# A change to a kernel

A Trainium2 kernel in raw Bass. Each change is traced through the code before it is run; then its result is given, and at the end why.

## The inputs

From the reference program:

~~~python
kernel_name = 'mk_gnn_resnorm_d2_gnn_r32_9b8321'
~~~

The reference program's inputs, by name, type and shape:

~~~text
x: float32 [3125, 128]
src: int32 [103125]
dst: int32 [103125]
edge_type_8: int32 [103125]
edge_weight: float32 [103125]
L0_gnn_conv_w: float32 [3, 128, 128]
L0_gnn_conv_b: float32 [3, 128]
L0_gnn_lin_w: float32 [128, 512]
L0_gnn_lin_b: float32 [128]
L1_gnn_bases: float32 [4, 128, 128]
L1_gnn_w_comp: float32 [8, 4]
~~~

## The kernel

This version passes the check below. Parts that the changes do not touch are left out, as marked.

~~~python
import concourse.bass as bass
from concourse import mybir
from contextlib import ExitStack
def build_program(nc, x, src, dst, etype, eweight, conv_w, conv_b, lin_w, lin_b, bases, w_comp, out):
    fp32, bf16 = mybir.dt.float32, mybir.dt.bfloat16
    i32, u32 = mybir.dt.int32, mybir.dt.uint32
    ALU = mybir.AluOpType
    ACT = mybir.ActivationFunctionType
    AX = mybir.AxisListType
    ds = bass.ds
    P = 128
    N, D = x.shape
    E = src.shape[0]
    LAYERS = conv_w.shape[0]
    RELS, NB = w_comp.shape
    BLK = 125
    NBLK = N // BLK
    ROWL = E // BLK
    TILES = -(-E // P)
    TPB = 33
    BT = 3
    TB = TPB // BT
    AHEAD = 4
    GB = [0, 12, 24, TPB]
    DN = 112
    DH = 13
    SN = N - DN * DH
    NCHK = -(-SN // P)
    LNODES = SN - P * (NCHK - 1)
    LTILES = -(-(LNODES * TPB) // P) + 6
    TS = TPB * (NCHK - 1) + LTILES
    NW = 64
    PG = -(-DH * DN // (2 * P))
    PAIRS = P * PG
    DC = TS + TS % 2
    EC = DC + PAIRS
    QD = DN // 8
    STEP = [QD * j // TPB for j in range(TPB + 1)]
    QA = 8
    DJ = 15
    DLEFT = NBLK - (TPB - DJ)
    KC = QA - (-DLEFT * QD // TPB)
    KR = QA - (-23 * QD // TPB)
    NP3 = 3 * NB
    ND = NB * NBLK
    assert NCHK == DH + 1 and DN == 8 * QD and KC < QD <= KR < QA + QD - 1 and PG <= 6
    PADN = 4095
    assert N == NBLK * BLK and E == ROWL * BLK and 0 < LNODES <= P
    BW = 5
    QW = BW * NBLK
    WIN = 256
    WUSE = WIN - BW
    UB = 5
    NBUK = UB * P
    PADDED = N + (NBUK * BW - N) // BW * (BW - 1)
    SSTEP = 165
    NSMP = E // SSTEP // BLK
    GRP = 4
    GN = GRP * BW
    NGRP = -(-(N // BW) // GRP)
    CH = 480
    GPC = CH // GN
    NCH = -(-N // CH)
    LASTG = NGRP - GPC * (NCH - 1)
    CW = [CH] * (NCH - 1) + [N - CH * (NCH - 1)]
    SW = [CH] * (NCH - 1) + [LASTG * GN]
    COFF = [CH * NBLK * c for c in range(NCH)]
    ADJ = COFF[-1] + NBLK * SW[-1]
    UBT = 4
    NUB = -(-NBLK // UBT)
    LAG = 4
    FIRST = 4
    WN = 40
    WBACK = 18
    LO = [P * j // TPB - WBACK for j in range(TPB)]
    AT = WBACK
    ABOVE = P - WBACK
    SPLIT = (P * BT) * 7 // TPB - WBACK
    HB = 7
    SPILL = LO[TPB - 1] + WN - P
    MAGIC = 12582912.0
    EPS = 1e-5
    BIG = 6 * P
    TAILR = TILES - BIG
    LEFT = E - (TILES - 1) * P
    ctx = ExitStack()
    with ctx:
        def sb(name, shape, dt):
            return ctx.enter_context(nc.sbuf_tensor(name, shape, dt))
        def sem(name):
            return ctx.enter_context(nc.semaphore(name))
        ps = ctx.enter_context(nc.psum_tensor("ps", [P, 8, 512], fp32))
# ... lines 93 to 113 left out
        def carve(byte, cols, dt, size):
            return arena[:, byte // 2:(byte + cols * size) // 2].bitcast(dt)
# ... lines 116 to 121 left out
        EW = UB * WIN
# ... lines 123 to 131 left out
        RAW = 7 * P
# ... lines 133 to 144 left out
        SLOTS = 4
# ... lines 146 to 152 left out
        OHC = 2 * P * GRP * 2
# ... lines 154 to 158 left out
        def after(byte, size):
            return -(-(byte + size) // 32) * 32
        A_DL = after(12544, 4 * TS)
        A_LO = after(A_DL, 4 * TS)
        A_CO = after(A_LO, 4 * PAIRS)
        A_TY = after(A_CO, 4 * NB * DC)
        A_W = after(A_TY, 4 * EC)
        A_LB = after(A_W, 4 * EC)
        A_DST = after(A_LB, 4 * D)
# ... lines 168 to 171 left out
        A_NODE = 73856
        A_INS = 78592
        A_HI = after(A_INS, 4 * PAIRS)
        A_CD = 90112
        A_YT = after(A_CD, 4 * NB * PAIRS)
        A_S0 = A_TY
        A_S1 = after(A_S0, 4 * DN * ND)
        A_CODE = max(115840, after(A_S1, 4 * DN * ND), after(A_YT, 4 * NBLK * D))
        A_CP = after(A_CODE, 4 * PAIRS)
        A_GAT = after(A_CP, 2 * NP3 * PAIRS)
        A_BN = after(A_GAT, 4 * TPB * D)
# ... lines 183 to 194 left out
        RAWD = (A_H2, after(A_H2, 4 * PAIRS), A_RAW2, A_RAW3)
# ... lines 196 to 210 left out
        carry = work[:, 0, :].rearrange("p (b n) -> p b n", b=NB)
        aggf = work[:, 1, :].rearrange("p (b n) -> p b n", b=NB)
        aggD = work[:, 2, 0:NB * DN].rearrange("p (b n) -> p b n", b=NB)
        accN = [ps[:, k, 0:NB * P].rearrange("p (b n) -> p b n", b=NB) for k in range(3)]
        bnst = carve(A_BN, UBT * 8, fp32, 4).rearrange("p (t s) -> p t s", t=UBT)
        mv = carve(A_BN + 128, NBLK * 2, fp32, 4).rearrange("p (t s) -> p t s", s=2)
        rstd = carve(A_BN + 352, NBLK, fp32, 4)
# ... lines 218 to 223 left out
        x1r = carve(0, NCHK * D, fp32, 4).rearrange("p (s d) -> p s d", s=NCHK)
# ... lines 225 to 227 left out
        x1rD = dinv_all[:, 0:DH * D].rearrange("p (s d) -> p s d", s=DH)
        MOVC = 2 * NP3 * NBLK * 2
# ... lines 230 to 233 left out
        CPW = NP3 * 2 * QD
        coefW = ps[:, 4, CP0:CP0 + CPW]
        coefQ = coefW.bitcast(bf16).rearrange("p (g m t) -> p g m t", m=NP3, t=2)
        coefF = coefP.rearrange("p g m t -> p (g m t)").bitcast(fp32)
        maskP = uall[:, 2 * NBLK * D + 1024:2 * NBLK * D + 1024 + 4 * QD * NBLK].rearrange("p (g v t) -> p g v t", v=NBLK, t=2)
        OCTET_BANKS = ((6, 7), (2, 6), (7, 2))
        def octet_bank(k, w):
            return (6, 2)[w] if k % QD == QD - 1 else OCTET_BANKS[k % QD % 3][w]
        MS = 4
        MOVN = MS * BT * NB * WN
        mov = hT[:, 0:MOVN].rearrange("p (s i b w) -> p s i b w", s=MS, i=BT, b=NB)
        basesS = hT[:, MOVN:MOVN + NB * D].rearrange("p (b d) -> p b d", b=NB)
# ... lines 246 to 265 left out
        table_d = nc.dram_tensor("table_scratch", [N, D], fp32, kind="Internal").ap()
        dinv_d = nc.dram_tensor("dinv_scratch", [NBUK * BW], fp32, kind="Internal").ap()
        start_d = nc.dram_tensor("start_scratch", [NBUK * BW], fp32, kind="Internal").ap()
        edge_d = [nc.dram_tensor(f"edge_scratch{a}", [P, TILES], dt, kind="Internal").ap()
                  for a, dt in enumerate((fp32, u32, fp32, fp32, fp32))]
        h_d = [nc.dram_tensor(f"h_scratch{l}", [P, N], fp32, kind="Internal").ap() for l in range(LAYERS)]
        y_d = nc.dram_tensor("first_term_scratch", [N, D], fp32, kind="Internal").ap()
        x1_d = nc.dram_tensor("x1_scratch", [N, D], fp32, kind="Internal").ap()
# ... lines 274 to 346 left out
        s_se = sem("octet_copied")
# ... lines 348 to 350 left out
        s_dv = sem("dense_variance")
# ... lines 352 to 360 left out
        s_fold = sem("chunk_folded")
        s_low = sem("lower_places_taken")
        s_af = sem("chunk_sum_ready")
        s_fin = sem("chunk_transformed")
        s_fv = sem("chunk_variance")
# ... lines 366 to 369 left out
        s_vch = sem("dve_chain")
# ... lines 371 to 397 left out
        NJ = 2 + 8 + NCH + 6
        def cover(j):
            need = min(N, (j + 1) * UBT * BLK)
            return -(-need // CH)
        def blocks_of(j):
            return range(UBT * j, min(NBLK, UBT * (j + 1)))
        def three(a):
            bank = 1 if a < 2 else 5
            return ps[:, bank:bank + 3, 2 * P * (a % 2):2 * P * (a % 2) + 2 * P]
        def agg_bank(l, c):
            return c % 3 if l == 0 else c % 5
        block = ctx.enter_context(nc.Block())
        GC = UBT * BLK
        GW = [min(N, GC * (c + 1)) - GC * c for c in range(NUB)]
        PASSES = 1 + LAYERS + NB
# ... lines 413 to 431 left out
        def general_pool(pool):
            pool.wait_ge(s_x1d, 16 * NUB)
            pool.wait_ge(s_cp, 1)
            nc.gpsimd.iota(g_iota[:, :], pattern=[[1, N]], base=0, channel_multiplier=0, allow_small_or_imprecise_dtypes=True).then_inc(e_io, 1)
            nc.gpsimd.memset(g_rows[:, :], 1.0).then_inc(e_io, 1)
            nc.gpsimd.memset(g_zero[:, :], 0.0).then_inc(e_io, 1)
# ... lines 438 to 450 left out
        def general_act(act):
            act.wait_ge(e_mm, TILES + 1)
            for c in range(NUB):
                ins = nc.scalar.activation(dinv_all[:, GC * c:GC * c + GW[c]], ps[:, c, 0:GW[c]], ACT.Sqrt, bias=onesf[:, 0:1])
                ins.then_inc(e_sq, 1)
            for l in range(LAYERS):
                for c in range(NUB):
                    act.wait_ge(e_min, NUB * l + c + 1)
                    nc.scalar.activation(work[:, 1, 0:GW[c]], work[:, 1, 0:GW[c]], ACT.Exp).then_inc(e_exp, 1)
            for r in range(2):
                act.wait_ge(e_var, r + 1)
                nc.scalar.activation(g_std[0:BLK, 0:NBLK], g_mv[0:BLK, :, 1], ACT.Sqrt, bias=epst[0:BLK, 0:1]).then_inc(e_std, 1)
        def general_dve(dve, link):
            V = nc.vector
# ... lines 465 to 474 left out
            def onehots(p):
                with dve.Fori(0, TILES) as t:
                    dve.wait_ge(e_mm, t + ((TILES + 1) * p + 1))
                    if p > 0:
                        V.tensor_copy(g_idx1[:, 0:1], g_src[:, ds(t, 1)]).then_inc(e_idx, 1)
                    if p <= LAYERS:
                        V.tensor_scalar(g_hot[:, :], g_iota[:, :], g_dst[:, ds(t, 1)], None, ALU.is_equal).then_inc(e_hot, 1)
                    else:
                        co = g_coef[:, ds(t, 1), p - 1 - LAYERS]
                        V.tensor_scalar(g_hot[:, :], g_iota[:, :], g_dst[:, ds(t, 1)], co, ALU.is_equal, ALU.mult).then_inc(e_hot, 1)
                dve.wait_ge(e_mm, (TILES + 1) * (p + 1))
            onehots(0)
# ... lines 487 to 511 left out
            def take(n, j, into):
                b0, nb = blocks_of(j)[0], len(blocks_of(j))
                dve.wait_ge(e_lin, NUB * n + j + 1)
                o = into[0:BLK, b0:b0 + nb, :]
                V.tensor_tensor(o, ps[0:BLK, 7, 0:nb * D].rearrange("p (s d) -> p s d", d=D), o, ALU.add).then_inc(e_lc, 1)
            def norm(r, v):
                for s in range(NBLK):
                    link(V.bn_stats(g_bn[0:BLK, 0:6], v[0:BLK, s, :]))
                    ins = V.bn_aggr(g_mv[0:BLK, s, :], g_bn[0:BLK, 0:6])
                    ins.then_inc(e_var, 1) if s == NBLK - 1 else link(ins)
                dve.wait_ge(e_std, r + 1)
                link(V.reciprocal(g_std[0:BLK, 0:NBLK], g_std[0:BLK, 0:NBLK]))
                for s in range(NBLK):
                    ins = V.tensor_scalar(v[0:BLK, s, :], v[0:BLK, s, :], g_mv[0:BLK, s, 0:1], g_std[0:BLK, s:s + 1], ALU.subtract, ALU.mult)
                    ins.then_inc((e_x1, e_y)[r], 1) if s == NBLK - 1 else link(ins)
# ... lines 527 to 542 left out
        def general_pe(pe):
            T = nc.tensor
            pe.wait_ge(e_io, 3)
            pe.wait_ge(e_ld, 16 * 8)
            def tiles(p):
                with pe.Fori(0, TILES) as t:
                    if p > 0:
                        pe.wait_ge(e_ga[p - 1], t * 16 + 16)
                    pe.wait_ge(e_hot, t + (TILES * p + 1))
                    for c in range(NUB):
                        last = T.matmul(ps[:, c, 0:GW[c]], g_rows[:, :], g_hot[:, GC * c:GC * c + GW[c]],
                                        start=False, stop=False, skip_group_check=True)
                    last.then_inc(e_mm, 1)
            def clear():
                for c in range(NUB):
                    last = T.matmul(ps[:, c, 0:GW[c]], g_zero[:, :], g_iota[:, 0:GW[c]],
                                    start=True, stop=False, skip_group_check=True)
                last.then_inc(e_mm, 1)
# ... lines 561 to 599 left out
        def _(sp):
# ... lines 601 to 628 left out
            with nc.allow_non_contiguous_dma(reason="a word per node"):
                for w in range(2):
                    for h in range(4):
                        sp.dma_start(wposf[32 * h:32 * h + 32, w, 0:G1], many[w, h]).then_inc(s_stl, 16)
                    for h in range(3):
                        sp.dma_start(wposf[32 * h:32 * h + 32, w, G1:PG], some[w, h]).then_inc(s_stl, 16)
            sp.wait_ge(s_ev, NJ)
            sp.wait_ge(s_tot, 2)
# ... lines 637 to 654 left out
            for j in range(NUB):
                b0, b1 = blocks_of(j)[0], blocks_of(j)[-1] + 1
                sp.wait_ge(s_x1, j + 1)
                sp.dma_start(x1_d[b0 * BLK:b1 * BLK, :].rearrange("(s p) d -> p s d", p=BLK), xb[0:BLK, b0:b1, :]).then_inc(s_x1d, 16)
            sp.dma_start(basesS[:, :, :], bases.rearrange("b i o -> i b o")).then_inc(s_bas, 16)
            FULL = P * (NCHK - 1)
            out_v = out[0:FULL, :].rearrange("(s p) d -> s p d", p=P)
            sp.wait_ge(s_flag, 1)
            covered = sp.value_load(flag[0:1, 0:1], min_val=0, max_val=1)
            with sp.If(covered == 1):
                sp.wait_ge(s_x1d, 16 * NUB)
                sp.dma_start(x1r[:, 0:NCHK - 1, :], x1_d[0:FULL, :].rearrange("(s p) d -> p s d", p=P)).then_inc(s_x1r, 16)
                sp.dma_start(x1r[0:LNODES, NCHK - 1, :], x1_d[FULL:SN, :]).then_inc(s_x1r, 16)
                sp.dma_start(x1rD[0:DN], x1_d[SN:N, :].rearrange("(s p) d -> p s d", p=DN)).then_inc(s_x1r, 16)
                sp.wait_ge(s_y, 1)
                sp.dma_start(out[0:P, :], ystage[:, 0, :]).then_inc(s_out, 16)
                out_w = out[SN:N, :].rearrange("(s p) d -> s p d", p=DN)
                with sp.Fori(1, NCHK - 1) as c:
                    sp.wait_ge(s_dy, c)
                    sp.dma_start(out_w[ds(c - 1, 1), :, :].rearrange("s p d -> (s p) d"), ystageD[0:DN, 0, :]).then_inc(s_dout, 16)
                    sp.wait_ge(s_y, c + 1)
                    sp.dma_start(out_v[ds(c, 1), :, :].rearrange("s p d -> (s p) d"), ystage[:, 0, :]).then_inc(s_out, 16)
                sp.wait_ge(s_dy, DH)
                sp.dma_start(out[N - DN:N, :], ystageD[0:DN, 0, :]).then_inc(s_dout, 16)
                sp.wait_ge(s_y, NCHK)
                sp.dma_start(out[FULL:SN, :], gat[0:LNODES, 0, :]).then_inc(s_out, 16)
                sp.wait_ge(s_out, 16 * NCHK)
# ... lines 682 to 758 left out
        def _(act):
            n = 0
            def take(dest, rows, cols):
                nonlocal n
                act.wait_ge(s_job, n + 1)
                nc.scalar.copy(dest, ps[0:rows, n % 7, 0:cols]).then_inc(s_ev, 1)
                n += 1
# ... lines 766 to 794 left out
            def write_block(c, i, slot):
                region = adj[:, COFF[c]:COFF[c] + NBLK * SW[c]].rearrange("p (s n) -> p s n", s=NBLK)
                k = GPC * c + 2 * i + slot
                act.wait_ge(s_blk, k + 1)
                at = i * (2 * GN) + slot * GN
                nc.scalar.copy(region[:, :, at:at + GN], ps[:, 3 + k % SLOTS, 0:GN * NBLK].rearrange("p (n s) -> p s n", s=NBLK), saturate=False).then_inc(s_ach, 1)
                counts = ps[:, 3 + k % SLOTS, 0:GN * NBLK]
                nc.scalar.activation(above[k % SLOTS], counts, ACT.Relu, bias=minus7[:, 0:1], accum_out=over[:, k:k + 1]).then_inc(s_adj, 1)
            def parts(l, t):
                if t < NUB:
                    b0, nb = blocks_of(t)[0], len(blocks_of(t))
                    act.wait_ge(s_uf, NUB * l + t + 1)
                    nc.scalar.copy(u[0:BLK, b0:b0 + nb, 0, :], work[0:BLK, t % 3, 0:nb * D].rearrange("p (s d) -> p s d", d=D)).then_inc(s_hi, 1)
                if 0 < t <= NUB:
                    b0, nb = blocks_of(t - 1)[0], len(blocks_of(t - 1))
                    act.wait_ge(s_r1, NUB * l + t)
                    nc.scalar.copy(u[0:BLK, b0:b0 + nb, 1, :], work[0:BLK, (t - 1) % 3, 0:nb * D].rearrange("p (s d) -> p s d", d=D)).then_inc(s_mid, 1)
            def exps(l, c):
                act.wait_ge(s_rd, 2 * NCH * l + 2 * c + 2)
                nc.scalar.activation(work[:, 1, 0:CW[c]], work[:, 1, 0:CW[c]], ACT.Exp).then_inc(s_exp, 1)
# ... lines 815 to 870 left out
            with act.If(covered == 1):
                def evict(c, k, half):
                    act.wait_ge(s_sb, c * QD + (k + 1))
                    at = 8 * (k % QD)
                    for w in range(2):
                        o = sD[half][0:BLK, :, at + w:at + 8:2]
                        nc.scalar.copy(o, ps[0:BLK, octet_bank(k, w), 0:4 * ND].rearrange("p (i m) -> p m i", i=4)).then_inc(s_se, 1)
                def root(c):
                    act.wait_ge(s_fv, c + 1)
                    nc.scalar.activation(fst[:, 8:9], fst[:, 7:8], ACT.Sqrt, bias=epst[:, 0:1]).then_inc(s_fs, 1)
                def root_dense(h):
                    act.wait_ge(s_dv, h + 1)
                    nc.scalar.activation(fstD[0:DN, 8:9], fstD[0:DN, 7:8], ACT.Sqrt, bias=epst[0:DN, 0:1]).then_inc(s_dsq, 1)
                def copy_dense(h):
                    act.wait_ge(s_dp, h + 1)
                    nc.scalar.copy(aggD[:, :, :].rearrange("p b n -> p (b n)"), ps[:, 5, 0:NB * DN]).then_inc(s_da, 1)
                def chunk(c, rank, half, following=True):
                    end = QA + QD if following else QD
                    for k in range(QA, end):
                        evict(c, k, half if k < QD else 1 - half)
                        if k == KC and rank >= 1:
                            copy_dense(c - 1)
                        if k == KR and rank >= 1:
                            root_dense(c - 1)
                        if k == KR + 1 and rank >= 1:
                            root(c - 1)
# ... lines 897 to 907 left out
                root(NCHK - 2)
                act.wait_ge(s_fv, NCHK)
                nc.scalar.activation(fst[0:LNODES, 8:9], fst[0:LNODES, 7:8], ACT.Sqrt, bias=epst[0:LNODES, 0:1]).then_inc(s_fs, 1)
            with act.Else():
                general_act(act)
        @block.vector
        def _(dve):
            chain = [0]
            def link(ins):
                chain[0] = chain[0] + 1
                ins.then_inc(s_vch, 1)
                dve.wait_ge(s_vch, chain[0])
            V = nc.vector
# ... lines 921 to 960 left out
            def degrees():
                dve.wait_ge(s_num, 1)
                link(V.tensor_copy(counts[:, :, :], ps[:, 7, 0:UB * (BW + 1)].rearrange("p (b k) -> p b k", b=UB)))
                link(V.tensor_tensor(deg[:, :, :], counts[:, :, 1:BW + 1], counts[:, :, 0:BW], ALU.subtract))
                link(V.memset(totals[:, 2:4], 0.0))
                V.tensor_reduce(totals[:, 0:1], deg[:, :, :], AX.XY, ALU.add).then_inc(s_tot, 1)
                dve.wait_ge(s_tot, 1)
                link(V.tensor_copy(degc[:, :, :], deg[:, :, :]))
                link(V.memset(flagf[:, :], 0.0))
                V.tensor_scalar(deg[:, :, :], deg[:, :, :], 1.0, None, ALU.max).then_inc(s_deg, 1)
            def starts():
                link(V.memset(wposf[:, :, :], 0.0))
                link(V.tensor_copy(nstart[:, :, 0], pos[:, 2, :]))
                for k in range(1, BW):
                    ins = V.scalar_tensor_tensor(nstart[:, :, k], degc[:, :, k - 1], -1.0, nstart[:, :, k - 1], ALU.add, ALU.add)
                    if k < BW - 1:
                        link(ins)
                    else:
                        ins.then_inc(s_st, 1)
                V.tensor_scalar(totals[0:1, 0:1], totals[0:1, 0:1], float(PADDED), None, ALU.subtract).then_inc(s_tot, 1)
            def roots():
                dve.wait_ge(s_sq, 1)
                V.reciprocal(deg[:, :, :], deg[:, :, :]).then_inc(s_dinv, 1)
            BANK0 = [0, 1, 2, 0, 1, 2, 0]
            def onehots(k, pair, first, groups=2):
                if not first:
                    dve.wait_ge(s_blk, k - (SLOTS - 2))
                for a in range(2):
                    w = (P, QW)[a]
                    codes = sT[a][:, ds(k * 8, 8 * groups)].rearrange("p (j t) -> p j t", t=2)
                    V.tensor_tensor(hot[pair][a][:, 0:GRP * groups, 0:w, :], iota_v[:, None, 0:w, :].broadcast_to([P, GRP * groups, w, 2]),
                                    codes[:, :, None, :].broadcast_to([P, GRP * groups, w, 2]), ALU.is_equal).then_inc(s_hot, 1)
            def scaled(l, t):
                b0, nb = blocks_of(t)[0], len(blocks_of(t))
                dve.wait_ge(s_w, NUB * l + t + 1)
                if t >= 3:
                    dve.wait_ge(s_u, NUB * l + t - 2)
                bank = BANK0[t] if l == 0 else 5 + t % 3
                wk = work[0:BLK, t % 3, 0:nb * D].rearrange("p (s d) -> p s d", d=D)
                V.tensor_tensor(wk, ps[0:BLK, bank, 0:nb * D].rearrange("p (s d) -> p s d", d=D),
                                dinv_col[0:BLK, b0:b0 + nb, None].broadcast_to([BLK, nb, D]), ALU.mult).then_inc(s_uf, 1)
# ... lines 1002 to 1050 left out
            def windows():
                dve.wait_ge(s_wev, 4)
                dve.wait_ge(s_nid, 2)
                link(V.tensor_tensor(dstD[:, :], dstD[:, :], nodeD[:, :], ALU.subtract))
                link(V.tensor_scalar(insD[:, :], dstD[:, :], 0.0, None, ALU.is_equal, ALU.add, accum_out=totals[:, 3:4]))
                link(V.tensor_tensor(wE[:, DC:EC], wE[:, DC:EC], insD[:, :], ALU.mult))
                link(V.tensor_scalar(srcHi[:, :], nloD[:, :], 0.5, 1.0 / BLK, ALU.add, ALU.mult))
                link(V.tensor_scalar(srcHi[:, :], srcHi[:, :], -0.5, MAGIC, ALU.add, ALU.add))
                link(V.tensor_scalar(srcHi[:, :], srcHi[:, :], MAGIC, None, ALU.subtract))
                link(V.scalar_tensor_tensor(nloD[:, :], srcHi[:, :], float(-BLK), nloD[:, :], ALU.mult, ALU.add))
                link(V.tensor_tensor(totals[:, 1:2], totals[:, 1:2], totals[:, 3:4], ALU.add))
# ... lines 1062 to 1100 left out
            L = LAYERS - 1
# ... lines 1102 to 1146 left out
            with dve.If(covered == 1):
                def indices(c, g, count=TPB):
                    a, w = GB[g], min(count, GB[g + 1]) - GB[g]
                    if w > 0:
                        V.tensor_copy(idxg[:, a:a + w], srcI[:, ds(c * TPB + a, w)]).then_inc(s_idx, 1)
                for g in range(3):
                    indices(0, g)
# ... lines 1154 to 1156 left out
                link(V.tensor_copy(ps[:, 4, WN:WN + P], iota_b.bitcast(fp32)))
                def moving(c, q, head, n=BT):
                    if q >= MS:
                        dve.wait_ge(s_mu, c * TB + (q - MS + 1))
                    elif not head and q < TB % MS:
                        dve.wait_ge(s_mu, c * TB - (TB % MS - 1 - q))
                    for i in range(n):
                        ins = V.scalar_tensor_tensor(mov[:, q % MS, i, :, :], iotaN.broadcast_to([P, NB, WN]),
                                                     dl[:, ds(c * TPB + (BT * q + i), 1)],
                                                     coefS[:, :, ds(c * TPB + (BT * q + i), 1)].broadcast_to([P, NB, WN]),
                                                     ALU.is_equal, ALU.mult)
                        if i == n - 1:
                            ins.then_inc(s_m, 1)
                HQ = QD // 2
                def refill(h, part, first):
                    if not first:
                        dve.wait_ge(s_md, 2 * (h * QD + (part - 1) * HQ))
                    w, g = CPW // 2, QD
                    V.tensor_copy(coefW[:, w * part:w * part + w], coefF[:, ds(h * CPW + w * part, w)]).then_inc(s_cf, 1)
                    hi = hiP[:, ds(h * (4 * QD) + 2 * g * part, 2 * g)].rearrange("p (g t) -> p g t", t=2)
                    V.tensor_tensor(maskP[:, g * part:g * part + g], iotaP[:, None, 0:NBLK, :].broadcast_to([P, g, NBLK, 2]),
                                    hi[:, :, None, :].broadcast_to([P, g, NBLK, 2]), ALU.is_equal).then_inc(s_mk, 1)
                def prepare(c, k):
                    h, m = c + k // QD, k % QD
                    if m == HQ and h + 1 < DH:
                        refill(h + 1, 0, False)
                    if m == 0 and h >= 1:
                        refill(h, 1, False)
                def octet(c, k):
                    if k >= QA:
                        dve.wait_ge(s_sb, c * QD + (k - 1))
                    elif k >= 2:
                        dve.wait_ge(s_sb, k - 1)
                    lo = loP[:, ds(c * (4 * QD) + 4 * k, 4)].rearrange("p (g t) -> p g t", t=2)
                    V.tensor_tensor(hotD[:, k % 2], iotaP[:, None, :, :].broadcast_to([P, 2, P, 2]),
                                    lo[:, :, None, :].broadcast_to([P, 2, P, 2]), ALU.is_equal).then_inc(s_md, 1)
                    if k % HQ == 0 or k == QA:
                        dve.wait_ge(s_mk, c * 2 + (k // HQ + 1))
                        dve.wait_ge(s_cf, c * 2 + (k // HQ + 1))
                    g = 2 * (k % QD)
                    V.tensor_tensor(movD[:, k % 2], maskP[:, g:g + 2, None, :, :].broadcast_to([P, 2, NP3, NBLK, 2]),
                                    coefQ[:, g:g + 2, :, None, :].broadcast_to([P, 2, NP3, NBLK, 2]), ALU.mult).then_inc(s_md, 1)
                def lower(c):
                    V.memset(aggf[:, :, ABOVE:P], 0.0)
                    V.tensor_tensor(aggf[:, :, 0:ABOVE], accN[0][:, :, AT:P], carry[:, :, 0:ABOVE], ALU.add).then_inc(s_low, 1)
                    dve.wait_ge(s_low, c + 1)
                def upper(c):
                    dve.wait_ge(s_mu, c * TB + TB)
                    link(V.tensor_tensor(aggf[:, :, SPLIT:P], accN[1][:, :, 0:P - SPLIT], aggf[:, :, SPLIT:P], ALU.add))
                    V.tensor_copy(carry[:, :, 0:SPILL], accN[1][:, :, P - SPLIT:P - SPLIT + SPILL]).then_inc(s_fold, 1)
                    dve.wait_ge(s_fold, c + 1)
                def ahead_of(c, batches):
                    dve.wait_ge(s_mu, c * TB + batches)
                    V.tensor_tensor(aggf[:, :, ABOVE:P], accN[0][:, :, 0:AT], aggf[:, :, ABOVE:P], ALU.add).then_inc(s_af, 1)
                def stats(c, bank=3):
                    dve.wait_ge(s_fin, c + 1)
                    yv = ystage[:, 1, :]
                    link(V.tensor_tensor(yv, ps[:, bank, 0:D], x1r[:, ds(c, 1), :].rearrange("p s d -> p (s d)"), ALU.add))
                    link(V.bn_stats(fst[:, 0:6], yv))
                    V.memset(fst[:, 10:11], 0.0)
                    V.bn_aggr(fst[:, 6:8], fst[:, 0:6]).then_inc(s_fv, 1)
                def stats_dense(h, bank=3):
                    dve.wait_ge(s_df, h + 1)
                    yv = ystageD[0:DN, 1, :]
                    link(V.tensor_tensor(yv, ps[0:DN, bank, 0:D], x1rD[0:DN, ds(h, 1), :].rearrange("p s d -> p (s d)"), ALU.add))
                    link(V.bn_stats(fstD[0:DN, 0:6], yv))
                    V.memset(fstD[0:DN, 10:11], 0.0)
                    V.bn_aggr(fstD[0:DN, 6:8], fstD[0:DN, 0:6]).then_inc(s_dv, 1)
                def norm_dense(h, first):
                    dve.wait_ge(s_dsq, h + 1)
                    link(V.reciprocal(fstD[0:DN, 9:10], fstD[0:DN, 8:9]))
                    if not first:
                        dve.wait_ge(s_dout, h * 16)
                    V.tensor_scalar(ystageD[0:DN, 0, :], ystageD[0:DN, 1, :], fstD[0:DN, 6:7], fstD[0:DN, 9:10], ALU.subtract, ALU.mult).then_inc(s_dy, 1)
                    dve.wait_ge(s_dy, h + 1)
                def norm(c, first, into=None):
                    dve.wait_ge(s_fs, c + 1)
                    link(V.reciprocal(fst[:, 9:10], fst[:, 8:9]))
                    if not first:
                        dve.wait_ge(s_out, c * 16)
                    V.tensor_scalar(ystage[:, 0, :], ystage[:, 1, :], fst[:, 6:7], fst[:, 9:10], ALU.subtract, ALU.mult).then_inc(s_y, 1)
                    dve.wait_ge(s_y, c + 1)
                def stats_last():
                    dve.wait_ge(s_fin, NCHK)
                    yv = ystage[0:LNODES, 1, :]
                    link(V.tensor_tensor(yv, ps[0:LNODES, 7, 0:D], x1r[0:LNODES, NCHK - 1, :], ALU.add))
                    link(V.bn_stats(fst[0:LNODES, 0:6], yv))
                    V.bn_aggr(fst[0:LNODES, 6:8], fst[0:LNODES, 0:6]).then_inc(s_fv, 1)
                def norm_last():
                    dve.wait_ge(s_fs, NCHK)
                    link(V.reciprocal(fst[0:LNODES, 9:10], fst[0:LNODES, 8:9]))
                    V.tensor_scalar(gat[0:LNODES, 0, :], ystage[0:LNODES, 1, :], fst[0:LNODES, 6:7], fst[0:LNODES, 9:10], ALU.subtract, ALU.mult).then_inc(s_y, 1)
                def chunk(c, rank, following=TPB):
                    end = QA + QD if following == TPB else QD
                    for q in range(TB):
                        if q == 0:
                            octet(c, QA)
                        moving(c, q, rank == 0)
                        if q == 0 and rank >= 1:
                            indices(c, 1)
                            upper(c - 1)
                            indices(c, 2)
                        for k in range(QA + 1, end):
                            if STEP.index(k - QA) - 1 in range(BT * q, BT * q + BT):
                                prepare(c, k)
                                octet(c, k)
                        if q == 8 and rank >= 1:
                            ahead_of(c, HB)
                            if rank == 1:
                                dve.wait_ge(s_x1r, 48)
                            stats_dense(c - 1)
                        if q == 7:
                            indices(c + 1, 0, following)
                        if q == 9:
                            if rank >= 1:
                                stats(c - 1)
                            else:
                                dve.wait_ge(s_mu, c * TB + HB)
                            lower(c)
                        if q == 10 and rank >= 1:
                            norm_dense(c - 1, rank == 1)
                            norm(c - 1, rank == 1)
# ... lines 1279 to 1288 left out
                C = NCHK - 1
# ... lines 1290 to 1293 left out
                    moving(C, q, False, min(BT, LTILES - BT * q))
                ahead_of(C, 2)
                stats_dense(DH - 1, 6)
                stats(C - 1)
                norm_dense(DH - 1, False)
                few = aggf[:, :, 0:LNODES]
                link(V.tensor_tensor(few, accN[0][:, :, AT:AT + LNODES], carry[:, :, 0:LNODES], ALU.add))
                dve.wait_ge(s_mu, C * TB + -(-LTILES // BT))
                V.tensor_tensor(few, accN[2][:, :, 0:LNODES], few, ALU.add).then_inc(s_af, 1)
                norm(C - 1, False)
                stats_last()
# ... lines 1305 to 1309 left out
        def _(pe):
            T = nc.tensor
# ... lines 1312 to 1318 left out
            def job(parts):
                nonlocal n
                if n >= 7:
                    pe.wait_ge(s_ev, n - 6)
                for o0, o1, src_ap, rows in parts:
                    last = T.transpose(ps[0:src_ap.shape[1], n % 7, o0:o1], src_ap, ident[0:rows, 0:rows])
                last.then_inc(s_job, 1)
                n += 1
# ... lines 1327 to 1347 left out
            def products(l, j):
                bank = BANK0[j] if l == 0 else 5 + j % 3
                for q, s in enumerate(blocks_of(j)):
                    last = T.matmul(ps[0:BLK, bank, D * q:D * (q + 1)], hT[:, BLK * s:BLK * (s + 1)],
                                    wT[:, l, :], start=True, stop=True)
                last.then_inc(s_w, 1)
            def build(k, slot, first, c=None, q0=0, count=0):
# ... lines 1355 to 1358 left out
                for at in range(2 * GRP):
# ... lines 1360 to 1364 left out
                    while done < count * (at + 1) // (2 * GRP):
                        one_row(0, c, q0 + done // 3, done % 3, first=(q0 == 0))
                        done += 1
            def one_row(l, c, s, k, first=False, end=False):
                region = adj[0:BLK, COFF[c]:COFF[c] + NBLK * SW[c]].rearrange("p (s n) -> p s n", s=NBLK)
                return T.matmul(ps[:, agg_bank(l, c), 0:CW[c]], u[0:BLK, s, k, :], region[:, s, 0:CW[c]],
                                start=(first and s == 0 and k == 0), stop=(end and k == 2))
            def rows(l, c, s, first=False, end=False):
                for k in range(3):
                    last = one_row(l, c, s, k, first, end)
                return last
# ... lines 1376 to 1401 left out
            for c in range(1, NCH):
# ... lines 1403 to 1416 left out
                if c == NCH - 1:
                    build(NGRP - 1, 0, False)
                rows(0, c - 1, NBLK - 1, end=True).then_inc(s_agg, 1)
            pe.wait_ge(s_adj, NGRP)
            pe.wait_ge(s_rd, 2 * (NCH - 1 - 3) + 1)
            for s in range(NBLK - 1):
                rows(0, NCH - 1, s, first=(s == 0))
            rows(0, NCH - 1, NBLK - 1, end=True).then_inc(s_agg, 1)
            def node_windows(turn):
                for a in (2 * turn, 2 * turn + 1):
                    for g in range(PG):
                        last = T.transpose(three(a)[:, g // 2, P * (g % 2):P * (g % 2) + P], rawDf[a][:, g, :], ident[:, :])
                    last.then_inc(s_wjob, 1)
            for l in range(1, LAYERS):
# ... lines 1431 to 1440 left out
                for c in range(NCH):
# ... lines 1442 to 1446 left out
                    if l == LAYERS - 1 and c == 3:
                        pe.wait_ge(s_wev, 4)
                        pe.wait_ge(s_tot, 3)
                        pe.wait_ge(s_dl, 1)
                        T.matmul(ps[0:1, 7, 0:3], onesf[:, 0:1], totals[:, 0:3], start=True, stop=True).then_inc(s_totp, 1)
                    for s in range(NBLK - 1):
                        if c == 0 and s % UBT == 0:
                            pe.wait_ge(s_u, NUB * l + s // UBT + 1)
                        rows(l, c, s, first=(s == 0))
                    if c == 0:
                        pe.wait_ge(s_u, NUB * l + NUB)
                    rows(l, c, NBLK - 1, end=True).then_inc(s_agg, 1)
            pe.wait_ge(s_flag, 1)
            pe.wait_ge(s_rel, LAYERS - 1)
# ... lines 1461 to 1475 left out
            with pe.If(covered == 1):
                pe.wait_ge(s_zero, 4)
                def tile(c, j, count):
                    q = j // BT
                    if j % BT == 0:
                        pe.wait_ge(s_g[q], c * (16 * BT) + 16 * min(BT, count - j))
                        pe.wait_ge(s_m, c * TB + (q + 1))
                    if j < (HB * BT if count == TPB else 2 * BT):
                        bank, a = 0, LO[j] + AT
                    elif count == TPB:
                        bank, a = 1, LO[j] - SPLIT
                    else:
                        bank, a = 2, LO[j]
                    last = T.matmul(accN[bank][:, :, a:a + WN], gat[:, j, :], mov[:, q % MS, j % BT, :, :], start=False, stop=False, skip_group_check=True)
                    if j % BT == BT - 1 or j == count - 1:
                        last.then_inc(s_mu, 1)
                def octet(c, k):
                    pe.wait_ge(s_md, 2 * (c * QD + (k + 1)))
                    if k >= 1:
                        pe.wait_ge(s_se, c * (2 * QD) + 2 * k - 1)
                    for i in range(4):
                        g, t = i // 2, i % 2
                        for part in range(3):
                            for w in range(2):
                                rows_of = slice(NW * w, NW * w + NW)
                                cols = movD[rows_of, k % 2, g, NB * part:NB * part + NB, :, t]
                                last = T.matmul(ps[:, octet_bank(k, w), ND * i:ND * i + ND].rearrange("p (b v) -> p b v", b=NB),
                                                hotD[rows_of, k % 2, g, :, t], cols, start=(part == 0), stop=(part == 2))
                    last.then_inc(s_sb, 1)
                def dense(s, half):
                    last = T.matmul(ps[:, 5, 0:NB * DN].rearrange("p (b n) -> p b n", b=NB), xb[0:BLK, s, :],
                                    sD[half][0:BLK].rearrange("p (b v) n -> p b v n", b=NB)[:, :, s, :], start=(s == 0), stop=(s == NBLK - 1))
                    if s == NBLK - 1:
                        last.then_inc(s_dp, 1)
                def finish(c, bank=3):
                    for b in range(NB):
                        last = T.matmul(ps[:, bank, 0:D], aggf[:, b, :], basesS[:, b, :], start=(b == 0), stop=(b == NB - 1))
                    last.then_inc(s_fin, 1)
                def finish_dense(h, bank=3):
                    pe.wait_ge(s_da, h + 1)
                    for b in range(NB):
                        last = T.matmul(ps[0:DN, bank, 0:D], aggD[:, b, :], basesS[:, b, :], start=(b == 0), stop=(b == NB - 1))
                    last.then_inc(s_df, 1)
                def opened(bank, n=2):
                    T.matmul(ps[:, bank, 0:n], zeros[:, 0:P], zeros[:, 0:n], start=True, stop=False, skip_group_check=True)
                def chunk(c, rank, half, following=True):
                    end = QA + QD if following else QD
                    octet(c, QA)
                    if rank >= 1:
                        pe.wait_ge(s_low, c)
                    opened(0, 2 if rank >= 1 else NB * P)
                    for j in range(TPB):
                        if j == HB * BT:
                            if rank >= 1:
                                pe.wait_ge(s_fold, c)
                            opened(1, 2 if rank >= 1 else NB * P)
                        tile(c, j, TPB)
                        if rank >= 1 and j < DLEFT:
                            dense(TPB - DJ + j, 1 - half)
                        if j == DJ:
                            pe.wait_ge(s_se, c * (2 * QD) + 2 * QD)
                        if j >= DJ:
                            dense(j - DJ, half)
                        if rank >= 1:
                            if j == 18:
                                if rank >= 2:
                                    pe.wait_ge(s_fv, c - 1)
                                finish_dense(c - 1)
                            if j == 24:
                                pe.wait_ge(s_af, c)
                                pe.wait_ge(s_dv, c)
                                finish(c - 1)
                        k = QA + STEP[j + 1]
                        if STEP[j] < STEP[j + 1] < QD and k < end:
                            octet(c, k)
                pe.wait_ge(s_var, NUB)
                for k in range(QA):
                    octet(0, k)
                pe.wait_ge(s_x1, NUB)
# ... lines 1555 to 1560 left out
                C = NCHK - 1
                pe.wait_ge(s_low, C)
                opened(0, NB * P)
                opened(2, NB * P)
                for j in range(LTILES):
# ... lines 1566 to 1568 left out
                    if j == LTILES - 1:
                        finish_dense(DH - 1, 6)
                        pe.wait_ge(s_af, C)
                        pe.wait_ge(s_dv, DH - 1)
                        finish(C - 1)
                pe.wait_ge(s_af, C + 1)
                for b in range(NB):
                    last = T.matmul(ps[0:LNODES, 7, 0:D], aggf[:, b, 0:LNODES], basesS[:, b, :], start=(b == 0), stop=(b == NB - 1))
# ... lines 1577 to 1579 left out
_INS = ['x', 'src', 'dst', 'edge_type_8', 'edge_weight', 'L0_gnn_conv_w', 'L0_gnn_conv_b', 'L0_gnn_lin_w',
        'L0_gnn_lin_b', 'L1_gnn_bases', 'L1_gnn_w_comp']
_OUTS = [((3125, 128), 'float32')]
def kernel(**inputs):
# ... lines 1584 to 1589 left out
    for name in _INS:
        a = _np.ascontiguousarray(inputs[name])
        arrays[f"in_{name}_dram"] = a
        args.append(nc.dram_tensor(f"in_{name}_dram", a.shape, _mybir.dt.from_np(a.dtype), kind="ExternalInput").ap())
    for i, (shape, dtype) in enumerate(_OUTS):
        dt = _mybir.dt.from_np(_np.dtype(dtype))
        args.append(nc.dram_tensor(f"out_{i}_dram", shape, dt, kind="ExternalOutput").ap())
# ... lines 1597 to 1601 left out
~~~

## The check

Each version is built for the chip and then run in the instruction-level simulator with its race detector on. The run must end, and the outputs must be finite and agree with the reference within bounds. A version can fail by a data race, a semaphore race, a deadlock, NaN or inf, wrong values, a read of memory that it has not written, or a refusal by the build. The simulator fills memory that was never written with NaN and refuses most reads of bytes that still belong to an earlier tile.

## Change 1, to the kernel above

~~~diff
--- before.py
+++ after.py
@@ -43,7 +43,7 @@
     KR = QA - (-23 * QD // TPB)
     NP3 = 3 * NB
     ND = NB * NBLK
-    assert NCHK == DH + 1 and DN == 8 * QD and KC < QD <= KR < QA + QD - 1 and PG <= 6
+    assert NCHK == DH + 1 and DN == 8 * QD and KC < QD <= KR < QA + QD - 1 and PG <= 6 and QA % 2 == 0 and QD % 2 == 0
     PADN = 4095
     assert N == NBLK * BLK and E == ROWL * BLK and 0 < LNODES <= P
     BW = 5
@@ -211,7 +211,11 @@
         carry = work[:, 0, :].rearrange("p (b n) -> p b n", b=NB)
         aggf = work[:, 1, :].rearrange("p (b n) -> p b n", b=NB)
         aggD = work[:, 2, 0:NB * DN].rearrange("p (b n) -> p b n", b=NB)
-        accN = [ps[:, k, 0:NB * P].rearrange("p (b n) -> p b n", b=NB) for k in range(3)]
+        HW = (NB * P - D) // NB
+        accN = [ps[:, k, 0:NB * w].rearrange("p (b n) -> p b n", b=NB) for k, w in enumerate((P, HW, P))]
+        assert P - SPLIT + SPILL <= HW
+        def turned(bank):
+            return ps[:, 1, NB * HW:NB * HW + D] if bank is None else ps[:, bank, 0:D]
         bnst = carve(A_BN, UBT * 8, fp32, 4).rearrange("p (t s) -> p t s", t=UBT)
         mv = carve(A_BN + 128, NBLK * 2, fp32, 4).rearrange("p (t s) -> p t s", s=2)
         rstd = carve(A_BN + 352, NBLK, fp32, 4)
@@ -236,9 +240,9 @@
         coefQ = coefW.bitcast(bf16).rearrange("p (g m t) -> p g m t", m=NP3, t=2)
         coefF = coefP.rearrange("p g m t -> p (g m t)").bitcast(fp32)
         maskP = uall[:, 2 * NBLK * D + 1024:2 * NBLK * D + 1024 + 4 * QD * NBLK].rearrange("p (g v t) -> p g v t", v=NBLK, t=2)
-        OCTET_BANKS = ((6, 7), (2, 6), (7, 2))
+        OCTET_BANKS = ((2, 3), (6, 7))
         def octet_bank(k, w):
-            return (6, 2)[w] if k % QD == QD - 1 else OCTET_BANKS[k % QD % 3][w]
+            return OCTET_BANKS[k % 2][w]
         MS = 4
         MOVN = MS * BT * NB * WN
         mov = hT[:, 0:MOVN].rearrange("p (s i b w) -> p s i b w", s=MS, i=BT, b=NB)
@@ -1208,17 +1212,17 @@
                 def ahead_of(c, batches):
                     dve.wait_ge(s_mu, c * TB + batches)
                     V.tensor_tensor(aggf[:, :, ABOVE:P], accN[0][:, :, 0:AT], aggf[:, :, ABOVE:P], ALU.add).then_inc(s_af, 1)
-                def stats(c, bank=3):
+                def stats(c, bank=None):
                     dve.wait_ge(s_fin, c + 1)
                     yv = ystage[:, 1, :]
-                    link(V.tensor_tensor(yv, ps[:, bank, 0:D], x1r[:, ds(c, 1), :].rearrange("p s d -> p (s d)"), ALU.add))
+                    link(V.tensor_tensor(yv, turned(bank), x1r[:, ds(c, 1), :].rearrange("p s d -> p (s d)"), ALU.add))
                     link(V.bn_stats(fst[:, 0:6], yv))
                     V.memset(fst[:, 10:11], 0.0)
                     V.bn_aggr(fst[:, 6:8], fst[:, 0:6]).then_inc(s_fv, 1)
-                def stats_dense(h, bank=3):
+                def stats_dense(h, bank=None):
                     dve.wait_ge(s_df, h + 1)
                     yv = ystageD[0:DN, 1, :]
-                    link(V.tensor_tensor(yv, ps[0:DN, bank, 0:D], x1rD[0:DN, ds(h, 1), :].rearrange("p s d -> p (s d)"), ALU.add))
+                    link(V.tensor_tensor(yv, turned(bank)[0:DN], x1rD[0:DN, ds(h, 1), :].rearrange("p s d -> p (s d)"), ALU.add))
                     link(V.bn_stats(fstD[0:DN, 0:6], yv))
                     V.memset(fstD[0:DN, 10:11], 0.0)
                     V.bn_aggr(fstD[0:DN, 6:8], fstD[0:DN, 0:6]).then_inc(s_dv, 1)
@@ -1251,20 +1255,23 @@
                     for q in range(TB):
                         if q == 0:
                             octet(c, QA)
+                            octet(c, QA + 1)
                         moving(c, q, rank == 0)
                         if q == 0 and rank >= 1:
                             indices(c, 1)
                             upper(c - 1)
                             indices(c, 2)
-                        for k in range(QA + 1, end):
+                        for k in range(QA + 2, end, 2):
                             if STEP.index(k - QA) - 1 in range(BT * q, BT * q + BT):
-                                prepare(c, k)
-                                octet(c, k)
-                        if q == 8 and rank >= 1:
-                            ahead_of(c, HB)
+                                for m in (k, k + 1):
+                                    prepare(c, m)
+                                    octet(c, m)
+                        if q == 6 and rank >= 1:
                             if rank == 1:
                                 dve.wait_ge(s_x1r, 48)
                             stats_dense(c - 1)
+                        if q == 8 and rank >= 1:
+                            ahead_of(c, HB)
                         if q == 7:
                             indices(c + 1, 0, following)
                         if q == 9:
@@ -1294,7 +1301,7 @@
                     moving(C, q, False, min(BT, LTILES - BT * q))
                 ahead_of(C, 2)
                 stats_dense(DH - 1, 6)
-                stats(C - 1)
+                stats(C - 1, 3)
                 norm_dense(DH - 1, False)
                 few = aggf[:, :, 0:LNODES]
                 link(V.tensor_tensor(few, accN[0][:, :, AT:AT + LNODES], carry[:, :, 0:LNODES], ALU.add))
@@ -1491,8 +1498,8 @@
                         last.then_inc(s_mu, 1)
                 def octet(c, k):
                     pe.wait_ge(s_md, 2 * (c * QD + (k + 1)))
-                    if k >= 1:
-                        pe.wait_ge(s_se, c * (2 * QD) + 2 * k - 1)
+                    if k >= 2:
+                        pe.wait_ge(s_se, c * (2 * QD) + 2 * (k - 1))
                     for i in range(4):
                         g, t = i // 2, i % 2
                         for part in range(3):
@@ -1507,27 +1514,30 @@
                                     sD[half][0:BLK].rearrange("p (b v) n -> p b v n", b=NB)[:, :, s, :], start=(s == 0), stop=(s == NBLK - 1))
                     if s == NBLK - 1:
                         last.then_inc(s_dp, 1)
-                def finish(c, bank=3):
+                def finish(c, bank=None):
                     for b in range(NB):
-                        last = T.matmul(ps[:, bank, 0:D], aggf[:, b, :], basesS[:, b, :], start=(b == 0), stop=(b == NB - 1))
+                        last = T.matmul(turned(bank), aggf[:, b, :], basesS[:, b, :],
+                                        start=(bank is not None and b == 0), stop=(b == NB - 1), skip_group_check=True)
                     last.then_inc(s_fin, 1)
-                def finish_dense(h, bank=3):
+                def finish_dense(h, bank=None):
                     pe.wait_ge(s_da, h + 1)
                     for b in range(NB):
-                        last = T.matmul(ps[0:DN, bank, 0:D], aggD[:, b, :], basesS[:, b, :], start=(b == 0), stop=(b == NB - 1))
+                        last = T.matmul(turned(bank)[0:DN], aggD[:, b, :], basesS[:, b, :],
+                                        start=(bank is not None and b == 0), stop=(b == NB - 1), skip_group_check=True)
                     last.then_inc(s_df, 1)
                 def opened(bank, n=2):
                     T.matmul(ps[:, bank, 0:n], zeros[:, 0:P], zeros[:, 0:n], start=True, stop=False, skip_group_check=True)
                 def chunk(c, rank, half, following=True):
                     end = QA + QD if following else QD
                     octet(c, QA)
+                    octet(c, QA + 1)
                     if rank >= 1:
                         pe.wait_ge(s_low, c)
                     opened(0, 2 if rank >= 1 else NB * P)
                     for j in range(TPB):
                         if j == HB * BT:
                             if rank >= 1:
-                                pe.wait_ge(s_fold, c)
+                                pe.wait_ge(s_dv, c)
                             opened(1, 2 if rank >= 1 else NB * P)
                         tile(c, j, TPB)
                         if rank >= 1 and j < DLEFT:
@@ -1537,17 +1547,19 @@
                         if j >= DJ:
                             dense(j - DJ, half)
                         if rank >= 1:
-                            if j == 18:
+                            if j == 12:
+                                pe.wait_ge(s_fold, c)
                                 if rank >= 2:
                                     pe.wait_ge(s_fv, c - 1)
+                                opened(1)
                                 finish_dense(c - 1)
                             if j == 24:
                                 pe.wait_ge(s_af, c)
-                                pe.wait_ge(s_dv, c)
                                 finish(c - 1)
                         k = QA + STEP[j + 1]
-                        if STEP[j] < STEP[j + 1] < QD and k < end:
+                        if STEP[j] < STEP[j + 1] < QD and STEP[j + 1] % 2 == 0 and k < end:
                             octet(c, k)
+                            octet(c, k + 1)
                 pe.wait_ge(s_var, NUB)
                 for k in range(QA):
                     octet(0, k)
@@ -1570,7 +1582,7 @@
                         finish_dense(DH - 1, 6)
                         pe.wait_ge(s_af, C)
                         pe.wait_ge(s_dv, DH - 1)
-                        finish(C - 1)
+                        finish(C - 1, 3)
                 pe.wait_ge(s_af, C + 1)
                 for b in range(NB):
                     last = T.matmul(ps[0:LNODES, 7, 0:D], aggf[:, b, 0:LNODES], basesS[:, b, :], start=(b == 0), stop=(b == NB - 1))
~~~

### Trace

1. The diff in order:
   - Assert: QA and QD must be even.
   - `accN[1]` narrows to HW per basis, and `turned(None)` names the tail of PSUM bank 1.
   - `OCTET_BANKS` becomes (2,3) for even k and (6,7) for odd k.
   - DVE `stats` and `stats_dense` read `turned`.
   - DVE octets go in pairs, and `stats_dense` moves from q 8 to q 6.
   - The tail passes bank 3 explicitly.
   - The PE octet waits on `s_se` for octet k-2.
   - `finish` and `finish_dense` drop start on bank 1.
   - In PE `chunk`, j 21 waits `s_dv`, j 12 waits `s_fold` and runs `opened(1)`, and octets are paired.

2. Numbers. NB = 4 is taken from `w_comp.shape`, printed as [8, 4]. QA = 8, QD = 14, TPB = 33, TB = 11, DLEFT = 7, KC = 11, KR = 18. SN = 1669, NCHK = 14, LNODES = 5, LTILES = 8. HW = 384/4 = 96, so `turned` is columns 384:512 of bank 1. The bank ends at 512, so it fits.

3. Does `accN[1]` still hold its windows? SPLIT = 81-18 = 63 and SPILL = 106+40-128 = 18. Tile 21 has a = 0, and tile 32 has a = 43 and ends at 83. `upper` reads 0:65 and 65:83. The new assert is 83 <= 96, so tile writes stay below column 384.

4. Octet schedule. STEP first reaches 2, 4, 6, 8, 10, 12 at indices 5, 10, 15, 19, 24, 29. PE therefore runs 8,9 at the start, then 10,11 after j 4, 12,13 after j 9, 14,15 after j 14, 16,17 after j 18, 18,19 after j 23 and 20,21 after j 28. DVE makes the same pairs at q 0, 1, 3, 4, 6, 7, 9. With `following` false, end = 14 and the last pair is 12,13. Each octet occurs once.

5. Octet banks against evictions. PE octet k waits `s_se >= 28c + 2(k-1)`, which means octets 0..k-2 are evicted. ACT may then be evicting k-1, which lies in the other pair. QD is even, so parity holds from k 21 of one chunk to k 8 of the next. No bank is shared.

6. `hotD` and `movD` slots: DVE octet k waits `s_sb` for octet k-2, the last user of slot k%2. `prepare(c, 14)` refills part 1 after octet 13 has been issued, and its `s_md` wait reads 2*14(c+1), through octet 13. `prepare(c, 21)` waits through octet 20. Octet 9 relies on the part-1 wait made at k == QA. Closed.

7. Could the new pairs deadlock?
   - ACT stops after evict 11 for `s_dp`, which the dense matmul at j 6 gives. PE octets 12 and 13 need only evicts 10 and 11.
   - `finish_dense` at j 12 needs `s_da`, `s_fold` (DVE q 0) and `s_fv >= c-1` (the chunk before).
   - DVE q 6 waits `s_df` from j 12.
   - PE j 21 waits `s_dv` from q 6.
   - `ahead_of` at q 8 needs seven batches, complete at j 20.
   - PE j 24 needs `s_af` from q 8, and DVE q 9 needs `s_fin` from j 24.
   - ACT root after evict 19 needs `s_fv`; PE octet 21 at j 28 needs evict 19 only.
   
   There is no cycle.

8. Accumulation bits in bank 1. At j 12 `opened(1)` clears the bank's bits, and `finish_dense` with start False overwrites on its first matmul and adds after. At j 21 another `opened(1)` clears them again without touching columns 384:512. `finish` at j 24 finds clear bits there and overwrites first. The Trainium skill's PSUM page gives this idiom for disjoint columns: start only on the first matmul of the bank. The values are right.

9. Data lifetimes. The `accN[1]` of chunk c-1 is read by `upper(c-1)` before `s_fold` reaches c, and j 12 waits that. `turned` from the dense half is read before `s_dv` reaches c, and j 21 waits that. The values of `stats(c-2)` are covered by `s_fv >= c-1`. `fstD` and `ystageD` are rewritten at q 6, after `norm_dense` of the chunk before ran at its q 10. Byte by byte, no access clashes.

10. Bank by bank, dense half: DVE reads bank 1 at q 6 between `s_df` and `s_dv`. During that time PE runs tiles 12 to 20 into bank 0 and octets into 2, 3, 6, 7. Before it writes bank 1 again, `pe.wait_ge(s_dv, c)` at j 21 holds it. Clean.

11. Bank by bank, other half. At j 24 PE runs `finish(c-1)`, whose last matmul gives `s_fin = c`. DVE at q 9 has issued `moving(c, 9)` and octets 20,21, then `dve.wait_ge(s_fin, c + 1)` with argument c-1 lets it read `turned(None)`, bank 1, all 128 partitions. What does PE do meanwhile? Tiles 25 and 26 follow with no wait, and tile 27 waits `s_g[9]` and `s_m`, which is given before the read. All write `accN[1]`, bank 1, all partitions. No `s_fv` wait stands between j 24 and j 32; the next is at j 12 of the following chunk.

12. Does a different column excuse it? The Trainium skill's PSUM page says a TensorE write and a VectorE read of one bank and quadrant collide even at disjoint columns, and that the hardware does not arbitrate. Before the change `stats` read bank 3, which nothing wrote during these tiles. For rank 1, c = 1, the overlap is already present.

13. Tail: `finish_dense(DH - 1, 6)` and `finish(C - 1, 3)` use banks whose evictions ended before `s_se` reached 28c+28 at j 15 of the last full chunk. `opened(2)` is covered likewise. At the front, octet 0 now writes bank 3 after `s_zero` and `s_var`; the last reader of bank 3 lies partly in lines left out, so nothing is claimed there.

14. Weighing: values, bits, slots and waits all hold. One fault was found: DVE's `stats(c-1)` read of bank 1 is unordered against PE tiles 25 onward into the same bank. It recurs in each chunk with rank >= 1. The forecast is a data race through a PSUM bank conflict, with the remaining doubt being whether the detector judges by bank or by bytes.

Verdict before the run: it fails with a data race (chance of passing: 38 in 100).

### Result

The version failed with a data race.

~~~text
PsumBankConflict: PSUM bank conflict (core 0): DVE READ(ps) and the earlier PE WRITE(ps) both use PSUM bank 1, partitions 0-31, and nothing orders them: the earlier instruction is PE instruction #4125 and engine DVE is only synchronized with PE instructions through #4118.
Prior Instruction I-12256 :  PE Matmult out=[dt.float32@ps_set+539:[[4096, 128], [96, 4], [1, 40]]] in=[dt.float32@hT_set+640:[[3125, 128], [1, 160]], dt.float32@arena_set+37920:[[39250, 128], [1, 128]]] start_tensor_calc=False stop_tensor_calc=False tile_size=(128, 128) tile_position=(0, 0) 
Current Instruction I-5051 : DVE TensorTensor wait:S[chunk_transformed]>=1 out=[dt.float32@arena_set+2176:[[39250, 128], [1, 128]]] in=[dt.float32@ps_set+896:[[4096, 128], [1, 128]], dt.float32@arena_set:[[39250, 128], [1, 128]]] op=AluOpType.add  update:S[dve_chain]++1
~~~

## Trying a fix

Step 11 found it: column 896 is `turned(None)` in `stats(0)`. Column 539 is tile 28 (`LO[28] - SPLIT` = 27), PE #4125; #4118 is `finish`'s last matmul, with tiles and dense matmuls between. PE must await `s_fv` before tile 25.

~~~diff
--- before.py
+++ after.py
@@ -1557,4 +1557,5 @@
                                 pe.wait_ge(s_af, c)
                                 finish(c - 1)
+                                pe.wait_ge(s_fv, c)
                         k = QA + STEP[j + 1]
                         if STEP[j] < STEP[j + 1] < QD and STEP[j + 1] % 2 == 0 and k < end:
~~~

`stats(c - 1)` raises `s_fv` to c after its linked PSUM read, so tiles 25 to 32 follow that read. The new risk is deadlock: before that signal DVE needs only six batches, octets through 19 and `s_fin`, all issued before the wait. The next `s_fv` increment needs a later `finish`, so the count is safe. A conflict in later chunks or the tail, hidden until now, remains possible. Chance of passing: 86 in 100.

The patched version passed the check.

The run confirms that waiting for `s_fv` before tile 25 ends the conflict without deadlock in the simulator; the patched version was not run on a chip. It cures the fault, giving up the overlap of `stats` with tiles 25 to 29, nearby dense matmuls and octets. The try's "needs only six batches" is false: `ahead_of(c, HB)` needs seven, and `stats_dense(c - 1)` needs `s_df` as well. Tile 20 ends the seventh batch and `finish_dense` runs at j 12, both before the new wait, so the deadlock argument still holds. Moving `finish` to j 29, before tile 30's `s_m` wait, is an untested alternative.

## Why change 1 failed

The deciding rule, in the skill's PSUM page and the message, is that a bank conflict is judged by bank and 32-partition quadrant, so disjoint columns do not help. Before the change `stats` read bank 3, which no tile writes in a full chunk, so tiles could run on beside it.

By that page, accesses that overlap on a chip raise status 1004, and the colliding read mostly gets wrong data, near the edge of the overlap even without that status. Neither version was run on one.

The trace in hindsight. The forecast was right. Step 11 decided it, and step 12 rightly applied the bank rule and named c = 1. Step 14's "against PE tiles 25 onward" is too wide: `moving(c, 10)` comes after `stats` on DVE, so tile 30's `s_m` wait already ordered tiles 30 to 32, leaving 25 to 29. Step 10's "tiles 12 to 20" should be 13 to 20, since `tile(c, j, TPB)` precedes `finish_dense` at j 12; its bank list also omits the dense matmuls into bank 5. Its conclusion stands. Step 2 took NB = 4; the message's `[96, 4]` confirms it. Step 14's doubt about the detector is settled: it judges by bank and partitions. Step 13 left the first use of bank 3 open behind left-out lines; the patched version's pass shows no conflict there in the simulator.

To carry over. When a result is moved into spare columns of a PSUM bank, check that waits order its reader against every access by another engine to the same bank and 32-partition quadrant, because disjoint columns do not prevent a conflict.
